# A change to a kernel

A Trainium2 kernel in Tile. Each change is traced through the code before it is run; then its result is given, and at the end why.

## The inputs

From the reference program:

~~~python
kernel_name = 'mk_xattn_ffn_d2_seqx_r4_7c2863'
~~~

The reference program's inputs, by name, type and shape:

~~~text
x: float32 [8, 256, 256]
ctx_768: float32 [8, 256, 192]
mask_BxS2_bf1: bool [8, 256]
L0_xattn_Wq: float32 [256, 256]
L0_xattn_Wk: float32 [192, 256]
L0_xattn_Wv: float32 [192, 256]
L0_xattn_Wo: float32 [256, 256]
L0_ffn_norm_gamma: float32 [256]
L0_ffn_slot_norm_gamma: float32 [256]
L0_ffn_slot_embeds: float32 [8, 128, 256]
L0_ffn_w1: float32 [8, 256, 1024]
L0_ffn_b1: float32 [8, 1024]
L0_ffn_w2: float32 [8, 1024, 256]
L0_ffn_b2: float32 [8, 256]
L1_xattn_w_q: float32 [256, 1024]
L1_xattn_w_k: float32 [192, 1024]
L1_xattn_w_v: float32 [192, 1024]
L1_xattn_w_out: float32 [1024, 256]
L1_xattn_b_out: float32 [256]
L1_ffn_W_r: float32 [256, 256]
L1_ffn_W_k: float32 [256, 256]
L1_ffn_W_v: float32 [256, 256]
L1_ffn_mu_r: float32 [256]
L1_ffn_mu_k: float32 [256]
~~~

## The kernel

This version passes the check below. Parts that the changes do not touch are left out, as marked.

~~~python
from contextlib import ExitStack
import concourse.bass as bass
import concourse.tile as tile
from concourse import mybir
from concourse.masks import make_identity
from concourse._compat import with_exitstack
F32 = mybir.dt.float32
U8 = mybir.dt.uint8
AF = mybir.ActivationFunctionType
ALU = mybir.AluOpType
AX = mybir.AxisListType
P = 128
B, S, D, C = 8, 256, 256, 192
NT = B * S // P
H = 16
HD0, HD1 = 16, 64
DA = H * HD1
E, SL, HID = 8, 128, 1024
BIG = float(2.0**100)
EPS = 1e-5
def run_grouped(steps, background, pieces, order, size=2):
    background = list(background)
    groups = [steps[i : i + size] for i in range(0, len(steps), size)]
    depth = max(len(s) for s in steps)
    for n in range(len(groups) + depth - 1):
        for k in order:
            if k is None:
                for piece in background[:pieces]:
                    piece()
                background = background[pieces:]
            elif 0 <= n - k < len(groups):
                for step in groups[n - k]:
                    if k < len(step) and step[k] is not None:
                        step[k]()
    for piece in background:
        piece()
def run_pipeline(steps, background=(), per_tick=1):
    background = list(background)
    depth = max(len(s) for s in steps)
    for n in range(len(steps) + depth - 1):
        for k in range(depth):
            i = n - k
            if 0 <= i < len(steps) and k < len(steps[i]) and steps[i][k] is not None:
                steps[i][k]()
        for _ in range(per_tick):
            if background:
                background.pop(0)()
    for piece in background:
        piece()
@with_exitstack
def kernel_body(ctx: ExitStack, tc: tile.TileContext, a: dict, out: bass.AP):
    nc = tc.nc
# ... lines 53 to 59 stand in the diff
        tc.keep_in_program_order(nc.tensor.transpose(out, in_, ident))
# ... lines 61 to 71 stand in the diff
    ident = const.tile([P, P], F32, name="ident")
    gam = const.tile([P, 2], F32, name="gam")
    sgam = const.tile([P, 2], F32, name="sgam")
    b1 = const.tile([P, E, HID // P], F32, name="b1")
    anyk = const.tile([P, B], F32, name="anyk")
    epsb = const.tile([P, 1], F32, name="epsb")
    make_identity(nc, ident)
    nc.gpsimd.memset(epsb, EPS)
    def load_x(p):
        nc.sync.dma_start(
            x_sb[:, 4 * p : 4 * p + 4, :],
            a["x"][512 * p : 512 * (p + 1), :].rearrange("(t p) d -> p t d", p=P),
        )
    def ln_half(half, name):
        mv = stat.tile([P, 8, 2], F32, tag="mv", name=f"mv_{name}")
        for i in range(8):
            st = stat.tile([P, 6], F32, tag="bst", bufs=4, name=f"bst_{name}_{i}")
            nc.vector.bn_stats(st, x_sb[:, half * 8 + i, :])
            nc.vector.bn_aggr(mv[:, i, :], st)
        rstd = stat.tile([P, 8], F32, tag="rstd", name=f"rstd_{name}")
        nc.scalar.activation(rstd, mv[:, :, 1], AF.Sqrt, bias=epsb)
        nc.vector.reciprocal(rstd, rstd)
        return mv, rstd
    def ln_pair(p, name):
        mv = stat.tile([P, 4, 2], F32, tag="mvp", bufs=4, name=f"mvp_{name}")
        for i in range(4):
            st = stat.tile([P, 6], F32, tag="bst", bufs=4, name=f"bst_{name}_{i}")
            nc.vector.bn_stats(st, x_sb[:, 4 * p + i, :])
            nc.vector.bn_aggr(mv[:, i, :], st)
        rstd = stat.tile([P, 4], F32, tag="rstdp", bufs=4, name=f"rstdp_{name}")
        nc.scalar.activation(rstd, mv[:, :, 1], AF.Sqrt, bias=epsb)
        nc.vector.reciprocal(rstd, rstd)
        return mv, rstd
    def normed(b, mv, scl, name, of=8):
        xh = work.tile([P, 2, D], F32, tag="xh", bufs=3, name=f"xh_{name}_{b}")
        for t in range(2):
            i = (2 * b + t) % of
            nc.vector.tensor_scalar(
                xh[:, t, :],
                x_sb[:, 2 * b + t, :],
                mv[:, i, 0:1],
                scl[:, i : i + 1],
                ALU.subtract,
                ALU.mult,
            )
        return xh
    def transposed(xh, name, turn=None):
        pt = ps_mm(f"pt_{name}")
        for c in range(2):
            for t in range(2):
                (turn or free_transpose)(
                    pt[:, c * 256 + t * P : c * 256 + (t + 1) * P],
                    xh[:, t, c * P : (c + 1) * P])
        return pt.rearrange("p (c n) -> p c n", c=2)
    moe_stats = {}
    moe_pool = ExitStack()
    snT = moe_pool.enter_context(tc.tile_pool(name="snp", bufs=1)).tile(
        [P, 2, E * SL], F32, name="snT"
    )
# ... lines 131 to 142 stand in the diff
        maskb = w0.tile([P, B * S], U8, name="maskb")
        nc.scalar.dma_start(maskb, a["mask"].partition_broadcast(P))
        wq = w0.tile([P, 2, 512], F32, name="wq")
        nc.scalar.dma_start(wq, a["wq0"].rearrange("(c p) f -> p c f", p=P))
        cq = w0.tile([P, 1], F32, name="cq")
        nc.scalar.dma_start(cq, a["cq"])
# ... lines 149 to 166 stand in the diff
        nc.vector.tensor_reduce(
            anyk, maskb.rearrange("p (b k) -> p b k", b=B), AX.X, ALU.max
        )
        ssq = stat.tile([P, E], F32, tag="ssq", bufs=1, name="ssq")
        def slot_sum(e):
            sq = work.tile([P, 2, D], F32, tag="xh", bufs=3, name=f"sq_{e}")
            nc.vector.tensor_tensor(sq[:, 0, :], se[:, e, :], se[:, e, :], ALU.mult)
            nc.vector.tensor_reduce(ssq[:, e : e + 1], sq[:, 0, :], AX.X, ALU.add)
        def slot_scale():
            nc.scalar.activation(ssq, ssq, AF.Sqrt)
            nc.vector.tensor_scalar(ssq, ssq, 1e-12, None, ALU.max)
            nc.vector.reciprocal(ssq, ssq)
            nc.vector.tensor_scalar(ssq, ssq, 16.0, None, ALU.mult)
        def slot_piece(e2):
            sn = work.tile([P, 2, D], F32, tag="xh", bufs=3, name=f"sn_{e2}")
            for t in range(2):
                e = 2 * e2 + t
                nc.vector.tensor_scalar(
                    sn[:, t, :], se[:, e, :], ssq[:, e : e + 1], None, ALU.mult
                )
            pt = transposed(sn, f"sn_{e2}", transpose)
            for c in range(2):
                nc.vector.tensor_scalar(
                    snT[:, c, e2 * 256 : (e2 + 1) * 256],
                    pt[:, c, :],
                    sgam[:, c : c + 1],
# ... lines 193 to 406 stand in the diff
        def routing(g):
            CT = pm.tile([P, 2, E, S], F32, tag="CT", bufs=2, name=f"CT_{g}")
            rzn = stat.tile([P, 4], F32, tag="rzn", bufs=2, name=f"rzn_{g}")
            slots = [
                pm.tile([P, 2, 2, SL], F32, tag="se", bufs=18, name=f"slots_{g}_{e}")
                for e in range(E)
            ]
            mv, rstd = moe_stats[g]
            scl = stat.tile([P, 4], F32, tag="scl", bufs=2, name=f"scl_{g}")
            def scales():
                nc.vector.tensor_tensor(scl, rstd, rstd, ALU.mult)
                nc.vector.tensor_tensor(scl, scl, mv[:, :, 1], ALU.mult)
                nc.scalar.activation(scl, scl, AF.Sqrt, scale=float(D))
                nc.vector.tensor_scalar(scl, scl, 1e-12, None, ALU.max)
                nc.vector.reciprocal(scl, scl)
                nc.vector.scalar_tensor_tensor(scl, scl, 16.0, rstd, ALU.mult, ALU.mult)
            steps = []
            for bl in range(2):
                b = 2 * g + bl
                st = {}
                def prepare(b=b, st=st):
                    st["xh"] = normed(b, mv, scl, "moe", of=4)
                    pt = transposed(st["xh"], f"xm_{b}")
                    xnT = pm.tile([P, 2, S], F32, tag="xnT", name=f"xnT_{b}")
                    for c in range(2):
                        nc.vector.tensor_scalar(
                            xnT[:, c, :], pt[:, c, :], gam[:, c : c + 1], None, ALU.mult
                        )
                    st["xnT"] = xnT
                def by_token(t, b=b, bl=bl, st=st):
                    pl = ps_big(f"ln_{b}_{t}")
# ... lines 438 to 446 left out
                    nm = stat.tile([P, 4], F32, tag="nm", bufs=4, name=f"nmn_{b}_{t}")
                    nc.vector.tensor_reduce(nm[:, 0:1], pl, AX.X, ALU.max, negate=True)
                    en = pm.tile([P, 1024], F32, tag="em", bufs=4, name=f"en_{b}_{t}")
                    z = stat.tile([P, 4], F32, tag="zm", bufs=4, name=f"zn_{b}_{t}")
                    nc.scalar.activation(
                        en, pl, AF.Exp, bias=nm[:, 0:1], accum_out=z[:, 0:1]
                    )
                    nc.vector.reciprocal(rzn[:, 2 * bl + t : 2 * bl + t + 1], z[:, 0:1])
                    st[f"en{t}"] = en
                    for m in range(2):
                        lg = pm.tile([P, 512], F32, tag="lg", bufs=6, name=f"lg_{b}_{t}_{m}")
                        nc.vector.tensor_copy(lg, pl[:, m * 512 : (m + 1) * 512])
                        st[f"lg{t}{m}"] = lg
                def turn_token(t, b=b, bl=bl, st=st):
                    for m in range(2):
                        pt = ps_mm(f"ptn_{b}_{t}_{m}")
                        for i in range(4):
                            e = 4 * m + i
                            nc.tensor.transpose(
                                pt[:, i * P : (i + 1) * P],
# ... lines 467 to 473 left out
                def by_slot(q, b=b, st=st):
# ... lines 475 to 482 left out
                    nm = stat.tile([P, 4], F32, tag="nm", bufs=4, name=f"nms_{b}_{q}")
# ... lines 484 to 487 left out
                    for i in range(4):
                        nc.scalar.activation(
# ... lines 490 to 492 left out
                            bias=nm[:, i : i + 1],
                            accum_out=z[:, i : i + 1],
# ... lines 495 to 500 left out
                def turn_slot(q, b=b, st=st):
                    dt = pm.tile([P, 2, 512], F32, tag="dt", bufs=2, name=f"dt_{b}_{q}")
                    for t in range(2):
                        pt = ps_mm(f"pts_{b}_{q}_{t}")
# ... lines 505 to 542 left out
            pieces = [scales]
# ... lines 544 to 550 left out
        def experts(g, slots):
# ... lines 552 to 594 left out
            def piece(e, hc):
                up(e, hc)
                if late:
                    late.pop(0)()
                if hc == HID // P - 1:
                    late.extend(lambda k=k: down(e, k) for k in range(8))
# ... lines 601 to 620 left out
        def finish(g, eos, CT, rzn):
            pieces = [
                lambda bl=bl, t=t: combine(g, bl, t, eos, CT, rzn)
# ... lines 624 to 629 left out
        pieces, slots, CT, rzn = routing(0)
        for piece in pieces:
            piece()
        ending = []
        for g in range(4):
# ... lines 635 to 637 left out
            if g < 3:
                moe_stats[g + 1] = ln_pair(g + 1, f"moe_{g + 1}")
                pieces, slots, CT, rzn = routing(g + 1)
# ... lines 641 to 648 left out
        for piece in late + ending:
# ... lines 650 to 652 left out
    with ExitStack() as l1:
        w1p = l1.enter_context(tc.tile_pool(name="w1p", bufs=1))
        p1 = l1.enter_context(tc.tile_pool(name="p1", bufs=2))
        wq = w1p.tile([P, 2, DA], F32, name="wq1")
        nc.sync.dma_start(wq, a["wq1"].rearrange("(c p) f -> p c f", p=P))
        wk = w1p.tile([P, 2, DA], F32, name="wk1")
        nc.sync.dma_start(wk[:, 0, :], a["wk1"][0:P, :])
        nc.sync.dma_start(wk[0:64, 1, :], a["wk1"][P:C, :])
        wv = w1p.tile([P, 2, DA], F32, name="wv1")
        nc.sync.dma_start(wv[:, 0, :], a["wv1"][0:P, :])
        nc.sync.dma_start(wv[0:64, 1, :], a["wv1"][P:C, :])
        wo = w1p.tile([P, DA // P, D], F32, name="wo1")
        nc.gpsimd.memset(wk[64:65, 1, :], 0.0)
        nc.gpsimd.memset(wv[64:65, 1, :], 0.0)
        nc.sync.dma_start(wo, a["wo1"].rearrange("(c p) f -> p c f", p=P))
        bo = w1p.tile([P, D], F32, name="bo1")
        nc.sync.dma_start(bo, a["bo1"].partition_broadcast(P))
        def proj1(b):
            QT = p1.tile([P, 8, S], F32, tag="QT", bufs=2, name=f"QT1_{b}")
            KT = p1.tile([P, 8, S], F32, tag="KT", bufs=2, name=f"KT1_{b}")
            V = p1.tile([P, 2, DA], F32, tag="V", bufs=2, name=f"V1_{b}")
            xT = p1.tile([P, 2, S], F32, tag="xT", bufs=1, name=f"xT1_{b}")
            tok = slice(S * b, S * (b + 1))
            def xt_piece():
                mv, rstd = xat_stats[b // 2]
                pt = transposed(normed(b, mv, rstd, "l1", of=4), f"x1_{b}", transpose)
                nc.vector.tensor_copy(xT, pt)
                for t in range(2):
                    nc.gpsimd.tensor_tensor(
                        x_sb[:, 2 * b + t, :], x_sb[:, 2 * b + t, :], bo, ALU.add
                    )
            def q_piece(t2):
                pq = ps_mm(f"q1_{b}_{t2}").rearrange("p (t n) -> p t n", t=2)
                for i in range(2):
                    t = 2 * t2 + i
                    for c in range(2):
                        matmul(
                            pq[:, i, :],
                            lhsT=wq[:, c, t * P : (t + 1) * P],
                            rhs=xT[:, c, :],
                            start=(c == 0),
                            stop=(c == 1),
                        )
                nc.vector.tensor_scalar(
                    QT[:, 2 * t2 : 2 * t2 + 2, :], pq, HD1**-0.5, None, ALU.mult
                )
            def k_piece(t2):
                pk = ps_mm(f"k1_{b}_{t2}").rearrange("p (t n) -> p t n", t=2)
                for i in range(2):
                    t = 2 * t2 + i
                    matmul(
                        pk[:, i, :],
                        lhsT=wk[:, 0, t * P : (t + 1) * P],
                        rhs=ctx0T[:, tok],
                        start=True,
                        stop=False,
                    )
                    matmul(
                        pk[:, i, :],
                        lhsT=wk[0:65, 1, t * P : (t + 1) * P],
                        rhs=ctx1T[0:65, tok],
                        start=False,
                        stop=True,
                    )
                nc.scalar.copy(KT[:, 2 * t2 : 2 * t2 + 2, :], pk)
            def v_piece(u, m):
                pv = ps_mm(f"v1_{b}_{u}_{m}")
                t0 = S * b + u * P
                cols = slice(m * 512, (m + 1) * 512)
                matmul(
                    pv, lhsT=ctx0T[:, t0 : t0 + P], rhs=wv[:, 0, cols], start=True, stop=False
                )
                matmul(
                    pv, lhsT=ctx1T[0:65, t0 : t0 + P], rhs=wv[0:65, 1, cols], start=False, stop=True
                )
                if m == 0:
                    nc.scalar.copy(V[:, u, cols], pv)
# ... lines 730 to 737 stand in the diff
            steps = []
            blk = {}
            for t in range(8):
                tag = f"1_{b}_{t}"
                st = {}
                def scores(t=t, tag=tag, st=st):
                    sc = ps_big(f"sc_{tag}").rearrange("p (h q k) -> p h q k", h=2, q=2)
                    for qb in range(2):
                        for i in range(2):
                            r = slice(64 * i, 64 * i + 64)
                            matmul(
                                sc[:, i, qb, :],
                                lhsT=QT[r, t, qb * P : (qb + 1) * P],
                                rhs=KT[r, t, :],
                                start=True,
                                stop=True,
                            )
                    nm = stat.tile([P, 2, 2], F32, tag="nm1", bufs=4, name=f"nm_{tag}")
                    nc.vector.tensor_reduce(nm, sc, AX.X, ALU.max, negate=True)
                    ex = p1.tile([P, 2, 2, S], F32, tag="ex", bufs=4, name=f"ex_{tag}")
                    z = stat.tile([P, 2, 2], F32, tag="z1", bufs=4, name=f"z_{tag}")
                    for qb in range(2):
                        for i in range(2):
                            nc.scalar.activation(
                                ex[:, i, qb, :],
                                sc[:, i, qb, :],
                                AF.Exp,
                                bias=nm[:, i, qb : qb + 1],
                                accum_out=z[:, i, qb : qb + 1],
                            )
                    st["ex"], st["z"] = ex, z
                def norm(tag=tag, st=st):
                    rz = stat.tile([P, 2, 2], F32, tag="rz1", bufs=4, name=f"rz_{tag}")
                    nc.vector.reciprocal(rz, st["z"])
                    ex = st["ex"].rearrange("p h q k -> p (h q) k")
                    nc.gpsimd.tensor_tensor(
                        ex,
                        ex,
                        rz.rearrange("p h q -> p (h q)").unsqueeze(2).to_broadcast([P, 4, S]),
                        ALU.mult,
                    )
                def transposes(tag=tag, st=st):
                    et = p1.tile([P, 2, 2, S], F32, tag="et", bufs=4, name=f"et_{tag}")
                    for i in range(2):
                        pt = ps_mm(f"pe_{tag}_{i}").rearrange("p (c q) -> p c q", c=2)
                        for qb in range(2):
                            for c in range(2):
                                transpose(
                                    pt[:, c, qb * P : (qb + 1) * P],
                                    st["ex"][:, i, qb, c * P : (c + 1) * P])
                        nc.vector.tensor_copy(et[:, i, :, :], pt)
                    st["et"] = et
                def values(t=t, tag=tag, st=st):
                    if t == 0:
                        blk["ot"] = p1.tile([P, 8, S], F32, tag="ot", bufs=2, name=f"ot_{tag}")
                    if t % 2 == 0:
                        blk["o"] = ps_o(f"o_{tag}").rearrange("p (t q) -> p t q", t=2)
                    for c in range(2):
                        for i in range(2):
                            h = 2 * t + i
                            matmul(
                                blk["o"][64 * i : 64 * i + 64, t % 2, :],
                                lhsT=V[:, c, h * HD1 : (h + 1) * HD1],
                                rhs=st["et"][:, i, c, :],
                                start=(c == 0),
                                stop=(c == 1),
                            )
                    if t % 2 == 1:
                        nc.scalar.copy(blk["ot"][:, t - 1 : t + 1, :], blk["o"])
                def project(tag=tag):
                    po = ps_mm(f"po_{tag}").rearrange("p (q d) -> p q d", q=2)
                    for qb in range(2):
                        for c in range(8):
                            matmul(
                                po[:, qb, :],
                                lhsT=blk["ot"][:, c, qb * P : (qb + 1) * P],
                                rhs=wo[:, c, :],
                                start=(c == 0),
                                stop=(c == 7),
                            )
                    nc.vector.tensor_tensor(
                        x_sb[:, 2 * b : 2 * b + 2, :], po, x_sb[:, 2 * b : 2 * b + 2, :], ALU.add
                    )
# ... lines 821 to 827 left out
        ops, pieces = proj1(0)
        for piece in pieces:
            piece()
        steps, background = [], []
        for b in range(B):
            steps += steps1(b, *ops)
            if b < B - 1:
                ops, pieces = proj1(b + 1)
# ... lines 836 to 838 left out
        background = [f or (lambda: None) for f in background]
        background.insert(80, half1)
        run_grouped(steps, background, 4, (0, 3, None, 1, 2))
    with ExitStack() as l1f:
# ... lines 843 to 854 left out
        steps = []
        for b in range(B):
            st = {}
            def mix(b=b, st=st):
                mv, rstd = ffn_stats[b // 4]
                pt = transposed(normed(b, mv, rstd, "ffn"), f"xf_{b}")
# ... lines 861 to 879 left out
            def keys(b=b, st=st):
                pk = ps_mm(f"pk_{b}")
# ... lines 882 to 907 left out
            def values(b=b, st=st):
                pv = ps_mm(f"pv_{b}")
                for t in range(2):
                    for d in range(2):
                        nc.tensor.matmul(
                            pv[:, t * D : (t + 1) * D],
                            lhsT=st["ka"][:, d, t * P : (t + 1) * P],
                            rhs=wts["wvT"][:, d, :],
                            start=(d == 0),
                            stop=(d == 1),
                        )
                y = pf_.tile([P, 2, D], F32, tag="y", name=f"y_{b}")
                yf = y.rearrange("p t d -> p (t d)")
                nc.vector.tensor_tensor(yf, pv, st["rs"], ALU.mult)
                nc.gpsimd.tensor_tensor(
                    yf, yf, x_sb[:, 2 * b : 2 * b + 2, :].rearrange("p t d -> p (t d)"), ALU.add
                )
                nc.sync.dma_start(
                    out[S * b : S * (b + 1), :].rearrange("(t p) d -> p t d", p=P), y
                )
            steps.append([mix, keys, values])
        run_pipeline(steps)
def _layout(i):
    import numpy as np
    f = lambda k: np.asarray(i[k])
    cols = lambda v: np.ascontiguousarray(v.reshape(2, P).T)
# ... lines 934 to 938 left out
    cq = np.zeros((P, 1), np.float32)
# ... lines 940 to 983 left out
~~~

## The check

Each version is built for the chip and then run in the instruction-level simulator with its race detector on. The run must end, and the outputs must be finite and agree with the reference within bounds. A version can fail by a data race, a semaphore race, a deadlock, NaN or inf, wrong values, a read of memory that it has not written, or a refusal by the build. The simulator fills memory that was never written with NaN and refuses most reads of bytes that still belong to an earlier tile. Tile gives a tile its slot at its first write; tiles of one tag take their slots in the order in which the code first writes them, while other ready work may be reordered; a deadlock over slots is found when the kernel is built. The race detector takes semaphore waits and drains, with what follows from them, as order. Queue order serves between TensorE's matmuls and transposes, except in the row-tile case below; on another engine it does not order a compute instruction's write after an earlier compute instruction's read, whatever the distance. It also counts as data races, when nothing orders them, two engines on one PSUM bank and 32-partition quadrant, reads included; two matmuls from different row tiles of one tiling mode into one bank and quadrant; and two Pool instructions in which different Q7 cores both read or both write the same 16 partitions, the cores being counted from each operand's start partition. A wait on an engine's compute instruction covers its earlier compute instructions. Most reads of SBUF or PSUM bytes last written under another tensor's name are refused, padding included.

## Change 1, to the kernel above

~~~diff
--- before.py
+++ after.py
@@ -53,7 +53,7 @@
     const = ctx.enter_context(tc.tile_pool(name="const", bufs=1))
     stat = ctx.enter_context(tc.tile_pool(name="stat", bufs=2))
     work = ctx.enter_context(tc.tile_pool(name="work", bufs=2))
-    ps = ctx.enter_context(tc.tile_pool(name="ps", bufs=1, space=bass.MemoryType.PSUM))
+    psum = {}
     def matmul(out, lhsT, rhs, start, stop):
         tc.keep_in_program_order(nc.tensor.matmul(out, lhsT=lhsT, rhs=rhs, start=start, stop=stop))
     def transpose(out, in_):
@@ -61,11 +61,11 @@
     def free_transpose(out, in_):
         nc.tensor.transpose(out, in_, ident)
     def ps_big(name):
-        return ps.tile([P, 1024], F32, tag="big", bufs=2, name=name)
+        return psum["pool"].tile([P, 1024], F32, tag="big", bufs=2, name=name)
     def ps_mm(name):
-        return ps.tile([P, 512], F32, tag="mm", bufs=3, name=name)
+        return psum["pool"].tile([P, 512], F32, tag="mm", bufs=3, name=name)
     def ps_o(name):
-        return ps.tile([P, 512], F32, tag="o", bufs=1, name=name)
+        return psum["pool"].tile([P, 512], F32, tag="o", bufs=1, name=name)
     x_sb = const.tile([P, NT, D], F32, name="x_sb")
     ctx0T = const.tile([P, B * S], F32, name="ctx0T")
     ctx1T = const.tile([P, B * S], F32, name="ctx1T")
@@ -131,12 +131,17 @@
     with ExitStack() as l0:
         w0 = l0.enter_context(tc.tile_pool(name="w0", bufs=1))
         p0 = l0.enter_context(tc.tile_pool(name="p0", bufs=2))
+        psum["pool"] = l0.enter_context(
+            tc.tile_pool(name="ps0", bufs=1, space=bass.MemoryType.PSUM)
+        )
         def load_ctx(p):
             cols = slice(512 * p, 512 * (p + 1))
             nc.sync.dma_start(ctx0T[:, cols], a["ctxT"][0:P, cols])
             nc.sync.dma_start(ctx1T[0:64, cols], a["ctxT"][P:C, cols])
         wk = w0.tile([P, 2, 512], F32, name="wk")
         nc.scalar.dma_start(wk[:, 0, :], a["wk0"][0:P, :])
+        nc.vector.memset(wk[64:66, 1, :], 0.0)
+        nc.vector.memset(wk[64:66, 1, HD0 + 1 : 512 : 32], 1.0)
         nc.scalar.dma_start(wk[0:65, 1, :], a["wk0"][P : C + 1, :])
         load_ctx(0)
         load_x(0)
@@ -149,18 +154,24 @@
         wv = w0.tile([P, 2, D], F32, name="wv")
         nc.sync.dma_start(wv[:, 0, :], a["wv0"][0:P, :])
         nc.sync.dma_start(wv[0:64, 1, :], a["wv0"][P:C, :])
-        nc.gpsimd.memset(wv[64:65, 1, :], 0.0)
+        nc.gpsimd.memset(wv[64:66, 1, :], 0.0)
         for p in range(1, 4):
             load_x(p)
         for p in range(1, 4):
             load_ctx(p)
-        wo = w0.tile([P, 2, D], F32, name="wo")
-        nc.sync.dma_start(wo, a["wo0"].rearrange("(c p) f -> p c f", p=P))
+        wo = w0.tile([P, 4, D], F32, name="wo")
+        nc.gpsimd.memset(wo, 0.0)
+        for j in range(4):
+            nc.sync.dma_start(
+                wo[32 * j : 32 * j + HD0, :, :],
+                a["wo0"].rearrange("(t j d) f -> j d t f", t=4, j=4)[j],
+            )
         se = w0.tile([P, E, D], F32, name="se")
         nc.sync.dma_start(se, a["slots"].rearrange("e s d -> s e d"))
         nc.sync.dma_start(gam, a["gamma"])
         nc.sync.dma_start(sgam, a["sgamma"])
         nc.sync.dma_start(b1, a["b1"])
+        nc.vector.memset(ctx1T[64:66, :], 1.0)
         nc.vector.tensor_scalar(
             ctx1T[64:65, :], maskb[64:65, :], -1.0, BIG, ALU.add, ALU.mult
         )
@@ -193,214 +204,213 @@
                     None,
                     ALU.mult,
                 )
-        Vs = [w0.tile([P, 4, H // 2, 3, HD0], F32, name=f"V0_{i}") for i in range(2)]
+        Vs = [w0.tile([P, 2, H, 32], F32, name=f"V0_{i}") for i in range(3)]
         for v in Vs:
-            nc.gpsimd.memset(v[:, :, :, 1, :], 0.0)
-        def proj0(p):
-            QT = p0.tile([P, 4, 512], F32, tag="QT", name=f"QT0_{p}")
-            KT = p0.tile([P, 4, 512], F32, tag="KT", name=f"KT0_{p}")
-            V = Vs[p % 2]
-            xT = p0.tile([P, 2, 512], F32, tag="xT", name=f"xT0_{p}")
-            tok = slice(512 * p, 512 * (p + 1))
-            def xt_piece(bl):
-                b = 2 * p + bl
+            nc.gpsimd.memset(v[:, :, :, HD0:32], 0.0)
+            nc.gpsimd.memset(v[:, :, :, HD0 : HD0 + 1], 1.0)
+        NMs = [w0.tile([P, 2, 4, P], F32, name=f"NM0_{i}") for i in range(2)]
+        for m in NMs:
+            nc.gpsimd.memset(m, 0.0)
+        def proj0(b):
+            to = {}
+            tok = slice(S * b, S * (b + 1))
+            def begin():
+                to["QT"] = p0.tile([P, 4, S], F32, tag="QT", bufs=3, name=f"QT0_{b}")
+                to["KT"] = p0.tile([P, 4, S], F32, tag="KT", bufs=3, name=f"KT0_{b}")
+                to["V"] = Vs[b % 3]
+                to["xT"] = p0.tile([P, 2, S], F32, tag="xT", bufs=2, name=f"xT0_{b}")
+            def xt_piece():
                 mv, rstd = stats0[b // 2]
                 pt = transposed(normed(b, mv, rstd, "l0", of=4), f"x0_{b}", transpose)
-                nc.vector.tensor_copy(xT[:, :, bl * S : (bl + 1) * S], pt)
-            def q_piece(t):
-                pq = ps_mm(f"q0_{p}_{t}")
-                for c in range(2):
+                nc.vector.tensor_copy(to["xT"], pt)
+            def q_piece(t2):
+                pq = ps_mm(f"q0_{b}_{t2}").rearrange("p (t n) -> p t n", t=2)
+                for i in range(2):
+                    t = 2 * t2 + i
+                    for c in range(2):
+                        matmul(
+                            pq[:, i, :],
+                            lhsT=wq[:, c, t * P : (t + 1) * P],
+                            rhs=to["xT"][:, c, :],
+                            start=(c == 0),
+                            stop=(c == 1),
+                        )
+                nc.vector.tensor_scalar(
+                    to["QT"][:, 2 * t2 : 2 * t2 + 2, :], pq, HD0**-0.5, cq, ALU.mult, ALU.add
+                )
+            def k_piece(t2):
+                pk = ps_mm(f"k0_{b}_{t2}").rearrange("p (t n) -> p t n", t=2)
+                for i in range(2):
+                    t = 2 * t2 + i
                     matmul(
-                        pq,
-                        lhsT=wq[:, c, t * P : (t + 1) * P],
-                        rhs=xT[:, c, :],
-                        start=(c == 0),
-                        stop=(c == 1),
-                    )
-                nc.vector.tensor_scalar(
-                    QT[:, t, :], pq, HD0**-0.5, cq, ALU.mult, ALU.add
-                )
-            def k_piece(t):
-                pk = ps_mm(f"k0_{p}_{t}")
-                matmul(
-                    pk, lhsT=wk[:, 0, t * P : (t + 1) * P], rhs=ctx0T[:, tok], start=True, stop=False
-                )
-                matmul(
-                    pk,
-                    lhsT=wk[0:65, 1, t * P : (t + 1) * P],
-                    rhs=ctx1T[0:65, tok],
-                    start=False,
-                    stop=True,
-                )
-                for bl in range(2):
-                    cols = slice(bl * S, (bl + 1) * S)
-                    nc.vector.tensor_scalar(
-                        KT[:, t, cols],
-                        pk[:, cols],
-                        anyk[:, 2 * p + bl : 2 * p + bl + 1],
-                        None,
-                        ALU.mult,
-                    )
-            def v_piece(u):
-                pv = ps_mm(f"v0_{p}_{u}")
+                        pk[:, i, :],
+                        lhsT=wk[:, 0, t * P : (t + 1) * P],
+                        rhs=ctx0T[:, tok],
+                        start=True,
+                        stop=False,
+                    )
+                    matmul(
+                        pk[:, i, :],
+                        lhsT=wk[0:66, 1, t * P : (t + 1) * P],
+                        rhs=ctx1T[0:66, tok],
+                        start=False,
+                        stop=True,
+                    )
+                nc.scalar.activation(
+                    to["KT"][:, 2 * t2 : 2 * t2 + 2, :], pk, AF.Copy, scale=anyk[:, b : b + 1]
+                )
+            def v_piece():
+                pv = ps_mm(f"v0_{b}")
                 for w in range(2):
-                    t0 = 512 * p + (2 * u + w) * P
+                    t0 = S * b + w * P
                     o = pv[:, w * D : (w + 1) * D]
                     matmul(
                         o, lhsT=ctx0T[:, t0 : t0 + P], rhs=wv[:, 0, :], start=True, stop=False
                     )
                     matmul(
-                        o, lhsT=ctx1T[0:65, t0 : t0 + P], rhs=wv[0:65, 1, :], start=False, stop=True
+                        o, lhsT=ctx1T[0:66, t0 : t0 + P], rhs=wv[0:66, 1, :], start=False, stop=True
                     )
                 for w in range(2):
                     nc.scalar.copy(
-                        V[:, 2 * u + w, :, 0:3:2, :],
-                        pv[:, w * D : (w + 1) * D].rearrange(
-                            "p (i e d) -> p i e d", i=H // 2, e=2
-                        ),
-                    )
-            pieces = [lambda bl=bl: xt_piece(bl) for bl in range(2)]
-            pieces += [lambda t=t: q_piece(t) for t in range(4)]
-            pieces += [lambda t=t: k_piece(t) for t in range(4)]
-            pieces += [lambda u=u: v_piece(u) for u in range(2)]
-            return (QT, KT, V), pieces
-        def steps0(p, QT, KT, V):
-            steps = []
-            for bl in range(2):
-                b = 2 * p + bl
-                blk = {}
-                for n in range(8):
-                    t, u = n // 2, n % 2
-                    heads = (4 * t + u, 4 * t + u + 2)
-                    tag = f"0_{b}_{n}"
-                    st = {}
-                    def scores(n=n, t=t, u=u, heads=heads, tag=tag, st=st, blk=blk, b=b, bl=bl):
-                        if n == 0:
-                            blk["Z"] = stat.tile([P, 2, H], F32, tag="Z0", bufs=2, name=f"Z_{tag}")
-                        sc = ps_big(f"sc_{tag}").rearrange("p (h q k) -> p h q k", h=2, q=2)
-                        for qb in range(2):
-                            for i in range(2):
-                                j = u + 2 * i
-                                r = slice(32 * j, 32 * j + HD0 + 1)
-                                q0 = bl * S + qb * P
-                                matmul(
-                                    sc[:, i, qb, :],
-                                    lhsT=QT[r, t, q0 : q0 + P],
-                                    rhs=KT[r, t, bl * S : (bl + 1) * S],
-                                    start=True,
-                                    stop=True,
-                                )
-                        nm = stat.tile([P, 2, 2], F32, tag="nm0", bufs=4, name=f"nm_{tag}")
-                        nc.vector.tensor_reduce(nm, sc, AX.X, ALU.max, negate=True)
-                        ex = p0.tile([P, 2, 2, S], F32, tag="ex", bufs=4, name=f"ex_{tag}")
-                        for qb in range(2):
-                            for i, h in enumerate(heads):
-                                nc.scalar.activation(
-                                    ex[:, i, qb, :],
-                                    sc[:, i, qb, :],
-                                    AF.Exp,
-                                    bias=nm[:, i, qb : qb + 1],
-                                    accum_out=blk["Z"][:, qb, h : h + 1],
-                                )
-                        st["ex"] = ex
-                    def transposes(tag=tag, st=st):
-                        et = p0.tile([P, 2, 2, S], F32, tag="et", bufs=4, name=f"et_{tag}")
-                        for i in range(2):
-                            pt = ps_mm(f"pe_{tag}_{i}").rearrange("p (c q) -> p c q", c=2)
-                            for qb in range(2):
-                                for c in range(2):
-                                    transpose(
-                                        pt[:, c, qb * P : (qb + 1) * P],
-                                        st["ex"][:, i, qb, c * P : (c + 1) * P])
-                            nc.vector.tensor_copy(et[:, i, :, :], pt)
-                        st["et"] = et
-                    def values(n=n, t=t, u=u, tag=tag, st=st, blk=blk, bl=bl):
-                        if n == 0:
-                            blk["o"] = ps_o(f"o_{tag}")
-                        for c in range(2):
-                            for i in range(2):
-                                pair = 2 * t + i
-                                g, half = pair % 4, pair // 4
-                                v = V[:, 2 * bl + c, pair, u : u + 2, :]
-                                matmul(
-                                    blk["o"][32 * g : 32 * g + 32, half * S : (half + 1) * S],
-                                    lhsT=v.rearrange("p e d -> p (e d)"),
-                                    rhs=st["et"][:, i, c, :],
-                                    start=(u == 0 and c == 0),
-                                    stop=(u == 1 and c == 1),
-                                )
-                    def weights(tag=tag, blk=blk):
-                        rz = stat.tile([P, 2, H], F32, tag="rz0", bufs=2, name=f"rz_{tag}")
-                        nc.vector.reciprocal(rz, blk["Z"])
-                        rb = p0.tile([P, 2, D], F32, tag="rb", bufs=1, name=f"rb_{tag}")
-                        nc.gpsimd.tensor_copy(
-                            rb.rearrange("p q (h d) -> p q h d", h=H),
-                            rz.unsqueeze(3).to_broadcast([P, 2, H, HD0]),
-                        )
-                        pz = ps_mm(f"pz_{tag}").rearrange("p (c q) -> p c q", c=2)
-                        for half in range(2):
-                            for qb in range(2):
-                                transpose(
-                                    pz[:, half, qb * P : (qb + 1) * P],
-                                    rb[:, qb, half * P : (half + 1) * P])
-                        zb = p0.tile([P, 2, S], F32, tag="zb", bufs=1, name=f"zb_{tag}")
-                        nc.scalar.copy(zb, pz)
-                        blk["zb"] = zb
-                    def scale(tag=tag, blk=blk):
-                        ot = p0.tile([P, 2, S], F32, tag="ot", bufs=2, name=f"ot_{tag}")
-                        nc.vector.tensor_tensor(
-                            ot, blk["o"].rearrange("p (c q) -> p c q", c=2), blk["zb"], ALU.mult
-                        )
-                        blk["ot"] = ot
-                    def project(tag=tag, blk=blk, b=b):
-                        po = ps_mm(f"po_{tag}").rearrange("p (q d) -> p q d", q=2)
-                        for qb in range(2):
-                            for half in range(2):
-                                matmul(
-                                    po[:, qb, :],
-                                    lhsT=blk["ot"][:, half, qb * P : (qb + 1) * P],
-                                    rhs=wo[:, half, :],
-                                    start=(half == 0),
-                                    stop=(half == 1),
-                                )
-                        nc.vector.tensor_tensor(
-                            x_sb[:, 2 * b : 2 * b + 2, :],
-                            po,
-                            x_sb[:, 2 * b : 2 * b + 2, :],
-                            ALU.add,
-                        )
-                    if n < 7:
-                        steps.append([scores, transposes, values])
-                    else:
-                        def last_transposes(transposes=transposes, weights=weights):
-                            transposes()
-                            weights()
-                        def last_values(values=values, scale=scale):
-                            values()
-                            scale()
-                        steps.append([scores, last_transposes, last_values, project])
-            return steps
+                        to["V"][:, w, :, 0:HD0],
+                        pv[:, w * D : (w + 1) * D].rearrange("p (h d) -> p h d", h=H),
+                    )
+            pieces = [xt_piece]
+            pieces += [lambda t=t: k_piece(t) for t in range(2)]
+            pieces += [v_piece]
+            pieces += [lambda t=t: q_piece(t) for t in range(2)]
+            return to, begin, pieces
+        def scores(q, k):
+            sc = psum["pool"].tile(
+                [P, 4, 2, S], F32, tag="sc", bufs=1, name="sc_" + "_".join(map(str, q or k))
+            )
+            if k:
+                b, t, kc = k
+                to = tos[b]
+                for j in range(4):
+                    r = slice(32 * j, 32 * j + HD0 + 2)
+                    matmul(
+                        sc[:, j, 1, :],
+                        lhsT=to["KT"][r, t, kc * P : (kc + 1) * P],
+                        rhs=to["QT"][r, t, :],
+                        start=True,
+                        stop=True,
+                    )
+            if q:
+                b, t, qb = q
+                for j in range(4):
+                    r = slice(32 * j, 32 * j + HD0 + 1)
+                    matmul(
+                        sc[:, j, 0, :],
+                        lhsT=tos[b]["QT"][r, t, qb * P : (qb + 1) * P],
+                        rhs=tos[b]["KT"][r, t, :],
+                        start=True,
+                        stop=True,
+                    )
+            if k:
+                ex = p0.tile([P, 4, S], F32, tag="ex", bufs=7, name="ex_" + "_".join(map(str, k)))
+                nc.scalar.activation(ex, sc[:, :, 1, :], AF.Exp)
+                to[f"ex{k[1]}{k[2]}"] = ex
+            if q:
+                nc.vector.tensor_reduce(
+                    NMs[(2 * b + t // 2) % 2][:, qb, t, HD0 + 1 : P : 32],
+                    sc[:, :, 0, :],
+                    AX.X,
+                    ALU.max,
+                    negate=True,
+                )
+        def pair_maxima(b, t2, to):
+            pt = ps_mm(f"nm_{b}_{t2}").rearrange("p (t q) -> p t q", t=2)
+            nm = NMs[(2 * b + t2) % 2]
+            for i in range(2):
+                for qb in range(2):
+                    transpose(pt[:, i, qb * P : (qb + 1) * P], nm[:, qb, 2 * t2 + i, :])
+            qt = to["QT"][:, 2 * t2 : 2 * t2 + 2, :]
+            nc.vector.tensor_tensor(qt, pt, qt, ALU.add)
+        def values(b, t2, to):
+            po = ps_o(f"o_{b}_{t2}").rearrange("p (t q) -> p t q", t=2)
+            for i in range(2):
+                t = 2 * t2 + i
+                for kc in range(2):
+                    for j in range(4):
+                        matmul(
+                            po[32 * j : 32 * j + 32, i, :],
+                            lhsT=to["V"][:, kc, 4 * t + j, :],
+                            rhs=to[f"ex{t}{kc}"][:, j, :],
+                            start=(kc == 0),
+                            stop=(kc == 1),
+                        )
+            if t2 == 0:
+                to["ot"] = p0.tile([P, 4, S], F32, tag="ot", bufs=2, name=f"ot_{b}")
+            zs = p0.tile([P, 2, S], F32, tag="zs", bufs=2, name=f"zs_{b}_{t2}")
+            nc.vector.stream_shuffle(zs, po, [HD0] * 32)
+            ot = to["ot"][:, 2 * t2 : 2 * t2 + 2, :]
+            nc.scalar.copy(ot, po)
+            nc.vector.reciprocal(zs, zs)
+            nc.gpsimd.tensor_tensor(ot, ot, zs, ALU.mult)
+        def project(b, qb, to):
+            if qb == 0:
+                to["po"] = ps_mm(f"po_{b}").rearrange("p (q d) -> p q d", q=2)
+            for t in range(4):
+                matmul(
+                    to["po"][:, qb, :],
+                    lhsT=to["ot"][:, t, qb * P : (qb + 1) * P],
+                    rhs=wo[:, t, :],
+                    start=(t == 0),
+                    stop=(t == 3),
+                )
+            if qb == 1:
+                nc.vector.tensor_tensor(
+                    x_sb[:, 2 * b : 2 * b + 2, :],
+                    to["po"],
+                    x_sb[:, 2 * b : 2 * b + 2, :],
+                    ALU.add,
+                )
+        whole = {}
+        def at(h, f):
+            whole.setdefault(h, []).append(f)
         stats0 = [ln_pair(0, "l0_0")]
-        ops, pieces = proj0(0)
-        for piece in pieces[6:10] + pieces[10:] + pieces[:6]:
-            piece()
+        tos = []
+        for b in range(B):
+            to, begin, pieces = proj0(b)
+            tos.append(to)
+            if b == 0:
+                begin()
+                for k in (1, 2, 3, 0, 4, 5):
+                    pieces[k]()
+            else:
+                at(8 * b - 8, begin)
+                for k in range(6):
+                    at(8 * b - 7 + k, pieces[k])
         stats0 += [ln_pair(p, f"l0_{p}") for p in range(1, 4)]
-        steps, background = [], []
-        for p in range(4):
-            steps += steps0(p, *ops)
-            if p < 3:
-                ops, pieces = proj0(p + 1)
-                background += pieces + [None] * (16 - len(pieces))
-            else:
-                background += [lambda e2=e2: slot_piece(e2) for e2 in range(4)]
-        for e in range(E):
-            background[12 + 16 * (e // 4) + e % 4] = lambda e=e: slot_sum(e)
-        def half0():
+        def finish_slots():
             moe_stats[0] = ln_pair(0, "moe_0")
             slot_scale()
-        background = [f or (lambda: None) for f in background]
-        background.insert(45, half0)
-        run_grouped(steps, background, 2, (0, 3, None, 1, 2))
+        for e in range(E):
+            at(9 + e, lambda e=e: slot_sum(e))
+        at(34, finish_slots)
+        for e2 in range(4):
+            at(58 + e2, lambda e2=e2: slot_piece(e2))
+        for b in range(B):
+            for qb in range(2):
+                at(8 * b + 15 + qb, lambda b=b, qb=qb: project(b, qb, tos[b]))
+        for h in range(8 * B + 9):
+            q, k = [
+                (i // 8, i % 8 // 2, i % 2) if 0 <= i < 8 * B else None for i in (h, h - 6)
+            ]
+            if q or k:
+                scores(q, k)
+            k = h - 4
+            if k % 4 == 0 and 0 <= k < 8 * B:
+                pair_maxima(k // 8, k % 8 // 4, tos[k // 8])
+            for f in whole.get(h, ()):
+                f()
+            k = h - 9
+            if k % 4 == 0 and 0 <= k < 8 * B:
+                values(k // 8, k % 8 // 4, tos[k // 8])
+    psum["pool"] = ctx.enter_context(
+        tc.tile_pool(name="ps", bufs=1, space=bass.MemoryType.PSUM)
+    )
     xat_stats = {}
     with ExitStack() as l0f:
         pm = l0f.enter_context(tc.tile_pool(name="pm", bufs=2))
@@ -730,8 +740,8 @@
                 else:
                     nc.vector.tensor_copy(V[:, u, cols], pv)
             pieces = [xt_piece]
+            pieces += [lambda t=t: k_piece(t) for t in range(4)]
             pieces += [lambda t=t: q_piece(t) for t in range(4)]
-            pieces += [lambda t=t: k_piece(t) for t in range(4)]
             pieces += [lambda u=u, m=m: v_piece(u, m) for u in range(2) for m in range(2)]
             return (QT, KT, V), pieces
         def steps1(b, QT, KT, V):
~~~

### Trace

1. Hunks, in order.
- The PSUM pool becomes a dictionary entry: `ps0` inside `l0`, `ps` afterwards.
- `wk` row 65 is added, with ones at columns 17, 49, and so on. `wv` is zeroed over rows 64 and 65.
- `wo` becomes [128,4,256], with zero padding and four DMAs. `ctx1T` row 65 becomes 1.0.
- Layer 0 attention is rewritten: `Vs` (3), `NMs` (2), tags QT, KT, xT, ex, ot, zs, sc, mm and o, and an `h` loop of 73 trips.
- In layer 1, K pieces now precede Q pieces.

2. PSUM space. `sc` is 4·2·256·4 = 8192 bytes, four banks at `bufs=1`; mm takes three and o takes one, so eight. `big` is not used inside `l0`. After `l0` closes, `ps` has big 2·2, mm 3 and o 1, again eight. `ps` is opened after `moe_pool` but outlives it. Where `moe_pool` closes is left out; it is an SBUF pool and `ps` a PSUM one, and no printed line shows a conflict.

3. Do different row tiles meet in one bank? `sc[:, j, 0, :]` and `sc[:, j, 1, :]` together fill 2048 bytes, so bank j. Both K- and Q-side matmuls for j use rows starting at 32j, so bank j only ever sees row tile j. Each is a single start/stop matmul, so clearing the bank's bits loses no partial sum. The index order `[P, 4, 2, S]` closes this.

4. Do ACT and DVE collide on `sc`? The Exp reads `sc[:, :, 1, :]` and the reduce reads `sc[:, :, 0, :]`, both in all four banks. Both are traced after every matmul of that tile, and Tile serializes two engines on one bank within a tensor. The Trainium skill (PSUM) counts such reads as collisions, so that serialization is needed, and it is there. The same holds for `stream_shuffle` and `nc.scalar.copy`, which both read `po`.

5. Algebra of the maximum. `wk` row 65 is 1 at columns 32j+17 and `ctx1T` row 65 is 1, so KT row 17 is `anyk`, provided the padded columns of `wk0` are zero; that layout is left out. Q-major scores use 17 rows (head, mask), so row 17 is not included in the max. The reduce writes -max at `HD0 + 1 : P : 32`: 17, 49, 81, 113, four columns for [P,4]. Transposed, that is row 32j+17, added into QT. All other NM columns were memset to zero, so other QT rows gain 0. The K-major product over 18 rows is s - max. For a batch with no key, KT is zero, every score is 0 and the softmax is uniform. Masked keys give about -2^100, exp 0. Finite throughout.

6. Is the row setup written in a sound order? `memset(wk[64:66...])`, the strided ones, then the DMA of rows 0..64 replaces row 64 and leaves row 65. `ctx1T[64:66]` is set to 1.0 and then row 64 is replaced with the mask term. Starts at partition 64 are quadrant starts. `wv[64:66]` is zero, so row 64's -2^100 and row 65's 1 add 0 to V. Every row of the K=66 matmuls is written.

7. Loop, first trips. Batch 0's pieces run before the loop. h=0: Q score (0,0,0), `begin` for batch 1. h=1..6: xT, two K, V, two Q for batch 1. h=4: `pair_maxima(0,0)`, with Q scores 0..3 already issued. h=6: K score i=0, after QT was updated. h=8: `pair_maxima(0,1)`; its first K score is h=10. h=9: K score i=3 and then `values(0,0)`, which needs i=0..3. All in order.

8. Middle and last trips. Batch 3's QT, KT and V are written at h=18..22; batch 0's last K score is at h=13 and `values(0,1)` is at h=13, so three slots suffice. NM index 2b+t//2 alternates: NM[0] is read at h=4 and rewritten at h=8. End: K score i=63 at h=69, `values(7,1)` at h=69, `project(7,·)` at 71 and 72, and the loop stops at 72. Nothing is dropped.

9. Deadlock over slots? `ex` has at most four live before `values`, plus later ones, against seven. `po` holds one mm bank from 8b+15 to 8b+16; only `pair_maxima` lies between, with two more slots. `sc` with one slot waits only on the Exp and reduce of the previous trip. `mvp` with four slots: `moe_0` at h=34 takes `l0_0`'s slot, last read at h=1. No cycle.

10. Values. lhsT is [128,32], so output quadrants 32j in one bank are different column tiles with full K. The kc=0/1 group closes before i=1 starts in the same quadrant. V column 16 is 1, so row 32j+16 is Z; columns 17..31 are zero. `Vs` memsets 16:32 to 0 and then 16:17 to 1, both starting at partition 0, so the Pool cores agree.

11. Is the shuffle legal? The mask has 32 entries, all 16, broadcasting each quadrant's Z row. The Trainium skill (VectorE) lists STREAM_SHUFFLE at 1× for PSUM operands too, so the source is allowed. `zs` is fully written and positive, so the reciprocal is finite. The Pool multiply touches only SBUF.

12. Projection. Head 4t+j sits at rows 32j..32j+15 of block t; the DMA `"(t j d) f -> j d t f"` with [j] puts the same rows there. The old pair layout also gave natural head order, so `wo0` fits. ot row 16 is about 1, but `wo` there is zero.

13. `AF.Copy` with `scale=anyk[:, b : b + 1]`: ACTIVATE accepts a per-partition scale pointer, and `anyk` is written in the `l0` prologue. `tensor_tensor(qt, pt, qt)` has one PSUM input, which is legal.

14. Names: the `sc` tiles at h=64..69 repeat earlier names such as `sc_7_1_0`, and `sc_1_0_0` reappears in layer 1. Tiles may share a default name in loops; no printed line refuses repeats. It stays a small risk.

15. SBUF. p0 goes from 80 KiB to 12+12+4+28+8+4 = 68; NMs add 8 and `wo` 2, V stays at 12. It shrinks slightly.

16. Layer 1 order. KT of batch b+1 is written at tick 4b or later, after batch b-1's scores ended at tick 4b-1. V keeps its position.

17. Weighing: no printed line gives a certain fault. The riskiest access is row 17 of QT, changed in place between the two score passes; `pair_maxima` at h-4 against K scores at h-6 closes it. Remaining doubt lies with repeated names, pool nesting and the unseen zero columns. The forecast is a pass.

Verdict before the run: it passes the check (chance of passing: 79 in 100).

### Result

The version passed the check. It also gave the right result on a Trainium2 chip.

## Why change 1 passed

A near version deadlocked:

~~~text
DeadlockException: Deadlock detected!
Tile xh_l1_6_7460 (needed by I-7461, InstTensorScalarPtr from kernel.py::109) is waiting for a slot of tag 'xh' of pool 'work' (bufs=3); all of that tag's slots are held by xh_l1_3_6334, xh_l1_4_6700, xh_l1_5_7066.
Tile V1_2_5612 (needed by I-6074, InstTensorCopy from kernel.py::739) is waiting for a slot of tag 'V' of pool 'p1' (bufs=2); all of that tag's slots are held by V1_0_5529, V1_1_5608.
Tile pe_1_1_0_0_6084 (needed by I-6085, InstMatmult from kernel.py::60) is waiting for a slot of tag 'mm' of pool 'ps' (bufs=3); all of that tag's slots are held by v1_2_0_0_6071, v1_2_0_1_6075, v1_2_1_0_6079.
[cut]
~~~

From that version to this one:

~~~diff
--- before.py
+++ after.py
@@ -742,6 +742,6 @@
             pieces = [xt_piece]
             pieces += [lambda t=t: k_piece(t) for t in range(4)]
+            pieces += [lambda t=t: q_piece(t) for t in range(4)]
             pieces += [lambda u=u, m=m: v_piece(u, m) for u in range(2) for m in range(2)]
-            pieces += [lambda t=t: q_piece(t) for t in range(4)]
             return (QT, KT, V), pieces
         def steps1(b, QT, KT, V):
~~~

The place in the edited lines that the near version tests is the order of layer 1's pieces. Tag `V` has two slots, so batch b+1's first V write needs batch b-1's last `values`. That stage is traced at tick 4b+1, after the background, because the order is `(0, 3, None, 1, 2)`. At four pieces a tick, with batches padded to 16 (the padding lines and the lines that put `values` in stage 2 are left out; the message fits both), the printed list gives `xt_piece` and three K pieces at tick 4b, then K and three Q, then Q and three V. From b=5 on, `background.insert(80, half1)` moves each piece one place later, which puts two V at tick 4b+2 and two at 4b+3. V is thus first written at tick 4b+2 for every b, after its slot's last reader. The `q_piece` line ahead of the `v_piece` line keeps this.

The near version puts V ahead of Q: tick 4b+1 runs K and three V pieces. For b=1 these are the named holders of all three mm slots, `v1_2_0_0`, `v1_2_0_1` and `v1_2_1_0`. Their copies need `V1_2`, which waits on `V1_0` and `V1_1`. `V1_0`'s last `values` matmuls follow the transpose into `pe_1_1_0_0` under `keep_in_program_order`, and that transpose waits for mm. The cycle closes; the `xh` wait is likely a consequence. The rule, slots at first write in code order, comes from the check's description and the message. That build gave no program, so nothing reached a chip.

The trace in hindsight. Step 16 came nearest: KT at tick 4b against scores ending at 4b-1 recounts correctly, but it rests on left-out padding lines, and "V keeps its position" is true without the one-tick margin (4b+2 against 4b+1) being worked out. Step 9's slot search covers layer 0 only. Steps 7 and 8 recount correctly, as does step 15's 80 against 68 KiB. The pass settles the doubts of steps 14 and 17 about repeated names, pool nesting and, for these inputs, the unseen zero columns of step 5; the right result on the chip agrees.

To carry over. When background pieces are reordered in a grouped pipeline, compute the tick of each double-buffered tile's first write and of its slot's last reader, and check whether the writes ahead of that reader can fill a shared PSUM tag that the reader's own chain needs.
